# A change to a kernel

A Trainium2 kernel in raw Bass. Each change is traced through the code before it is run; then its result is given, and at the end why.

## The inputs

From the reference program:

~~~python
kernel_name = 'mk_vit_tower_cls_d2_tok_img1024_r4_108501'
~~~

The reference program's inputs, by name, type and shape:

~~~text
x: float32 [8, 1, 512, 256]
cls_tok: float32 [1, 1, 256]
L0_tok_w_qkv: float32 [768, 256]
L0_tok_b_qkv: float32 [768]
L0_tok_w_out: float32 [256, 256]
L0_tok_b_out: float32 [256]
L0_attn_W_alpha_w: float32 [256, 256]
L0_attn_W_alpha_b: float32 [256]
L0_attn_W_B_w: float32 [256, 256]
L0_attn_W_B_b: float32 [256]
L0_attn_W_C_w: float32 [256, 256]
L0_attn_W_C_b: float32 [256]
L0_attn_D_param: float32 [256]
L0_attn_ln_w: float32 [256]
L0_attn_ln_b: float32 [256]
L0_ffn_w1: float32 [1024, 256]
L0_ffn_conv_w: float32 [1024, 1, 3]
L0_ffn_conv_b: float32 [1024]
L0_ffn_w2: float32 [256, 1024]
L1_attn_W_in: float32 [1024, 256]
L1_attn_conv_w: float32 [512, 1, 4]
L1_attn_conv_b: float32 [512]
L1_attn_A_log: float32 [512, 16]
L1_attn_W_dt: float32 [512, 64]
L1_attn_b_dt: float32 [512]
L1_attn_W_B: float32 [16, 256]
L1_attn_W_C: float32 [16, 256]
L1_attn_W_out: float32 [256, 512]
L1_ffn_w_gate: float32 [1024, 256]
L1_ffn_w_up: float32 [1024, 256]
L1_ffn_w_down: float32 [256, 1024]
~~~

## The kernel

This version passes the check below. Parts that the changes do not touch are left out, as marked.

~~~python
from contextlib import ExitStack
import numpy as np
import concourse.bass as bass
from concourse import mybir
F32 = mybir.dt.float32
BF16 = mybir.dt.bfloat16
ALU = mybir.AluOpType
ACT = mybir.ActivationFunctionType
AX_X = mybir.AxisListType.X
RADD = bass.bass_isa.ReduceOp.add
B, S, D = 8, 512, 256
T = S + 1
P = 128
KT = D // P
H, HD = 16, 16
HG = 4
NG = H // HG
QT = S // P
HID = 1024
HT = HID // P
DI, NS, DTR = 512, 16, 64
DT = DI // P
PAIR = 2
# ... lines 24 to 27 left out
SPLIT = T // 2 + 1
CHUNKS = ((0, P), (P, P), (SPLIT, P), (SPLIT + P, P), (2 * P, 1))
BANK = 512
ROWS_MAX = 6 * HD
KROWS = ROWS_MAX + 3
# ... lines 33 to 35 left out
_n = 0
for _name, _k in (("bq", 2), ("bk", 2), ("bo", 2), ("lnw", 2), ("lnb", 2), ("ba", 2), ("bB", 2), ("bC", 2),
                  ("Dp", 2), ("cls", 2), ("cw", 3 * HT), ("cb", HT), ("mw", 4 * DT), ("mb", DT), ("bdt", DT),
                  ("alog", DT * NS)):
    VEC[_name] = _n
# ... lines 41 to 47 stand in the diff
def tile_count(shared, p, c):
    mine = [k for k in range(HT) if (k in shared) == (c in shared)]
    return p * len(mine) + mine.index(c) + 1
Q_STEPS = (3, 3, 4, 5)
GU_ORDER = ["G0", "G1"] + [n for c in range(HT - 2) for n in (f"G{c + 2}", f"U{c}")] + [f"U{HT - 2}", f"U{HT - 1}"]
def plan_fills():
# ... lines 54 to 60 left out
    def quantiser(q):
        each(f"T{q}")
        each(f"I{q}", f"S{q}")
# ... lines 64 to 107 left out
UNITS = {k: i for i, k in enumerate(plan_units())}
def build(nc, x, w, scratch, out):
    with ExitStack() as ctx:
        def sb(name, shape, dt=F32):
            return ctx.enter_context(nc.sbuf_tensor(name, shape, dt))
        signals = []
        def signal(name):
            signals.append(ctx.enter_context(nc.semaphore(name)))
            return signals[-1]
        wq = sb("wq", [P, KT, D]); wk = sb("wk", [P, KT, D]); wv = sb("wv", [P, KT, D])
        bv = sb("bv", [P, D])
        wo = sb("wo", [P, NG, D])
        wa = sb("wa", [P, KT, D]); wB = sb("wB", [P, KT, D]); wC = sb("wC", [P, KT, D])
        w1 = sb("w1", [P, KT, HID], BF16); w2 = sb("w2", [P, HT, D], BF16)
        wg = sb("wg", [P, KT, HID], BF16); wu = sb("wu", [P, KT, HID], BF16); wd = sb("wd", [P, HT, D], BF16)
        wx = sb("wx", [P, KT, DI]); wz = sb("wz", [P, KT, DI])
        wdt = sb("wdt", [DTR, DI])
        wbc = sb("wbc", [P, KT, 96])
        wout = sb("wout", [P, DT, D])
# ... lines 127 to 132 stand in the diff
        eps = sb("eps", [P, 1]); eps_sq = sb("eps_sq", [P, 1])
        wsum = sb("wsum", [P, 8]); wtot = sb("wtot", [P, 8]); wscale = sb("wscale", [P, 8])
        winv = sb("winv", [P, 8])
        tok = sb("tok", [P, PAIR, 5, len(CHUNKS)])
        hres = sb("hres", [P, PAIR, KT, T])
        onorm = sb("onorm", [P, NG, S])
        osb = sb("osb", [P, S]); lsum = sb("lsum", [P, S])
        negmax = sb("negmax", [P, HG * QT]); nm_rest = sb("nm_rest", [P, HG * QT])
        nm_parts = sb("nm_parts", [P, 96], BF16)
        nm_rows = sb("nm_rows", [96, P], BF16)
        bcp = sb("bcp", [96, PAIR, T + 1], BF16)
        big = sb("big", [P, 2 * (2 * HT * T + 16)])
        mid = sb("mid", [P, PAIR * 4 * DT * T])
        probs = big[:, 0:2 * HG * QT * S].rearrange("p (b j k q) -> p b j k q", b=2, j=HG, k=QT)
        qkf = big[:, 0:PAIR * 4 * S].rearrange("p (b t q) -> p b t q", b=PAIR, t=4)
        mb = mid[:, 0:H * S].bitcast(BF16)
        q_stack = mb[:, 0:H * S].rearrange("p (h q) -> p h q", h=H)
        k_stack = mb[:, H * S:2 * H * S].rearrange("p (h q) -> p h q", h=H)
        vaug = mid[:, H * S:H * S + PAIR * QT * H * 32].rearrange("p (b k h e) -> p b k h e", b=PAIR, k=QT, h=H)
        o_ = H * S + PAIR * QT * H * 32
        parts = [t[:, o:o + 3 * 2 * S].bitcast(BF16).rearrange("p (c t q) -> p c t q", c=3, t=4)
# ... lines 154 to 156 left out
        def big8(p, n):
            o = p * 2 * W8 + n * W8
            return big[:, o:o + W8].rearrange("p (c t) -> p c t", c=HT)
        def big_un(p):
            o = p * 2 * W8
            return big[:, o:o + KT * T].rearrange("p (c t) -> p c t", c=KT)
        def big_sq(p):
            o = p * 2 * W8 + KT * T
            return big[:, o:o + KT * T].rearrange("p (c t) -> p c t", c=KT)
        def big4(p, n):
            o = p * 2 * W8 + 2 * KT * T + n * DT * T
            return big[:, o:o + DT * T].rearrange("p (c t) -> p c t", c=DT)
# ... lines 169 to 172 left out
            o = p * 4 * DT * T + n * T
            return mid[:, o:o + T]
        def mid4(p, n):
            o = p * 4 * DT * T + n * DT * T
            return mid[:, o:o + DT * T].rearrange("p (c t) -> p c t", c=DT)
# ... lines 178 to 190 stand in the diff
            o = s * 2 * BANK + BANK - SPLIT
            return psum[0:rows, o:o + T]
        def flat_slot(name, p):
            s, _ = FILLS[name, p]
            return psum[:, s * 2 * BANK:s * 2 * BANK + BANK]
        def chunk(name, p, c):
            s, _ = FILLS[name, p]
            bank = psum[:, s * 2 * BANK:s * 2 * BANK + len(CHUNKS) * P].rearrange("p (c m) -> p c m", m=P)
            return bank[:, c]
        def unit(key):
            b = UNITS[key] % 3
            return psum[:, b * BANK:(b + 1) * BANK]
        def st_unit(v):
# ... lines 204 to 215 stand in the diff
        weights_in = ctx.enter_context(nc.semaphore("weights_in"))
        raw_in = ctx.enter_context(nc.semaphore("raw_in"))
        setup_pool = ctx.enter_context(nc.semaphore("setup_pool"))
        setup_dve = ctx.enter_context(nc.semaphore("setup_dve"))
        setup_act = ctx.enter_context(nc.semaphore("setup_act"))
# ... lines 221 to 228 left out
        pads = signal("pads")
# ... lines 230 to 274 left out
        z_silu = signal("z_silu")
        bc_split = signal("bc_split")
        sp_pre = signal("sp_pre")
        sp_act = signal("sp_act")
        sp_round = signal("sp_round")
        sp_sum = signal("sp_sum")
        dt_ready = signal("dt_ready")
# ... lines 282 to 287 stand in the diff
        scanned = signal("scanned")
        hc_ready = signal("hc_ready")
        y_summed = signal("y_summed")
        gated = signal("gated")
# ... lines 292 to 348 left out
        def _(sp):
# ... lines 350 to 362 left out
            sp.wait_ge(setup_dve, SETUP_DVE)
# ... lines 364 to 410 left out
        def _(pe):
# ... lines 412 to 414 left out
            with pe.Fori(0, TURNS) as i:
# ... lines 416 to 422 left out
                def fill(name, p, products, rows=P):
                    slot_free(name, p)
                    o = slot(name, p, rows)
                    for a, b in ((0, SPLIT), (SPLIT, T)):
                        for n, (lhs, rhs) in enumerate(products):
                            mm = nc.tensor.matmul(o[:, a:b], lhs, rhs[:, a:b], start=(n == 0),
# ... lines 429 to 446 left out
                def token_maxima(q):
                    for p in range(PAIR):
                        pe.wait_ge(absmax_part, q_of(q, p))
                        slot_free(f"T{q}", p)
                        for c, (t0, n) in enumerate(CHUNKS):
                            mm = nc.tensor.transpose(chunk(f"T{q}", p, c)[0:n, :], mid1(p, 6)[:, t0:t0 + n], ident[:, :])
                        mm.then_inc(full[FILLS[f"T{q}", p][0]], 1)
                def token_rows(q):
                    for p in range(PAIR):
                        for name, which, step in (("I", 2, q_inverse(q, p)), ("S", 3, q_step(q, p, Q_STEPS[q]))):
# ... lines 457 to 459 left out
                            for c, (t0, n) in enumerate(CHUNKS):
                                mm = nc.tensor.matmul(o[:, t0:t0 + n], tok[0:n, p, which, c:c + 1].broadcast_to([n, P]),
                                                      ident[0:n, 0:n], start=True, stop=True)
                            mm.then_inc(full[FILLS[f"{name}{q}", p][0]], 1)
                for p in range(PAIR):
                    pe.wait_ge(x_in[p], i * 16 + 16)
                    for name, wt, c in (("q0", wq, 0), ("q1", wq, 1), ("k0", wk, 0), ("k1", wk, 1)):
                        slot_free(name, p)
                        for k in range(KT):
                            mm = nc.tensor.matmul(flat_slot(name, p), wt[:, k, c * P:(c + 1) * P], xin[:, p, k],
                                                  start=(k == 0), stop=(k == KT - 1))
                        mm.then_inc(full[FILLS[name, p][0]], 1)
                    for c in range(2):
                        slot_free(f"v{c}", p)
                        o = flat_slot(f"v{c}", p).rearrange("p (t e) -> p t e", t=2)
                        for t in range(2):
                            q0 = (2 * c + t) * P
                            for k in range(KT):
                                mm = nc.tensor.matmul(o[:, t], xin[:, p, k, q0:q0 + P], wv[:, k],
# ... lines 479 to 490 left out
                    nc.tensor.matmul(unit(("S", h, t)), q_stack[0:ROWS_MAX, h % H, t * P:(t + 1) * P],
                                                  k_stack[0:ROWS_MAX, h % H, :], start=True, stop=True).then_inc(
                                                      unit_full, 1)
                def shifted(h, t):
# ... lines 495 to 499 left out
                    mm = nc.tensor.matmul(st_unit(v)[:, t % 2], k_stack[0:KROWS, h % H, t * P:(t + 1) * P],
                                          q_stack[0:KROWS, h % H, :], start=True, stop=True)
                    if t % 2:
                        mm.then_inc(st_full, 1)
                def values(g, t):
# ... lines 505 to 508 left out
                    for j in range(HG):
                        mm = nc.tensor.matmul(pv_bank[32 * j:32 * j + 32, :], vaug[:, g // NG, t, HG * (g % NG) + j],
                                              probs[:, g % 2, j, t], start=(t == 0), stop=(t == QT - 1))
                    if t == QT - 1:
                        mm.then_inc(pv_done, 1)
                def project(p, c):
                    pe.wait_ge(o_normed, NG * (p + 1))
                    unit_ready(("O", p, c))
                    for g in range(NG):
                        mm = nc.tensor.matmul(unit(("O", p, c)), wo[:, g, c * P:(c + 1) * P], onorm[:, g],
                                              start=(g == 0), stop=(g == NG - 1))
                    mm.then_inc(unit_full, 1)
# ... lines 521 to 571 left out
                for p in range(PAIR):
                    for c in range(DT):
                        fill(f"x{c}", p, [(wx[:, k, c * P:(c + 1) * P], big_un(p)[:, k]) for k in range(KT)])
                for p in range(PAIR):
                    for c in range(DT):
# ... lines 577 to 621 stand in the diff
                layer_norm(4, lambda p: hres[:, p])
                token_maxima(2)
                token_rows(2)
                for p in range(PAIR):
                    pe.wait_ge(q_ready, q_of(2, p))
                    for name in GU_ORDER:
                        wt, c = (wg if name[0] == "G" else wu), int(name[1])
# ... lines 629 to 639 left out
        def _(act):
            def run(o, a, func, **kw):
                return nc.scalar.activation(o, a, func, **kw)
# ... lines 643 to 645 left out
            act.wait_ge(setup_dve, 1)
            run(aneg[:, :], vec[:, VEC["alog"]:VEC["alog"] + DT * NS], ACT.Exp).then_inc(setup_act, 1)
            act.wait_ge(setup_dve, SETUP_DVE)
            with act.Fori(0, TURNS) as i:
                act.wait_ge(turn_start, i + 1)
                act.nop(nofuse=True)
                def copy_rows(q):
                    for p in range(PAIR):
                        for n, name in enumerate(("I", "S")):
                            wait_full(act, f"{name}{q}", p)
                            run(mid1(p, 8 + n), slot(f"{name}{q}", p), ACT.Copy).then_inc(rows_copied, 1)
                def layer_norm(q):
                    for p in range(PAIR):
# ... lines 659 to 661 left out
                        run(sq, xc, ACT.Square).then_inc(ln_squared, 1)
# ... lines 663 to 667 left out
                def rstd(n, name, row, **kw):
                    for p in range(PAIR):
                        wait_full(act, name, p)
                        run(mid1(p, row), slot(name, p), ACT.Ln, **kw).then_inc(ln_rstd, 1)
                    for p in range(PAIR):
                        act.wait_ge(ln_rstd, 2 * PAIR * n + p + 1)
                        run(mid1(p, row), mid1(p, row), ACT.Exp, scale=-0.5).then_inc(ln_rstd, 1)
                load_ln_exp()
                for p in range(PAIR):
                    for c, name in enumerate(("q0", "q1", "k0", "k1")):
                        bias = col("bq" if c < 2 else "bk", c % 2)
                        wait_full(act, name, p)
                        run(qkf[:, p, c], flat_slot(name, p), ACT.Identity, bias=bias).then_inc(qk_f32, 1)
                        run(parts[p][:, 0, c], flat_slot(name, p), ACT.Identity, bias=bias).then_inc(qk_high, 1)
                act.wait_ge(qk_rest, 3 * PAIR)
                act.wait_ge(full[FILLS["v1", PAIR - 1][0]], FILLS["v1", PAIR - 1][1] + 1)
                for s in range(LAG_ST, STEPS + 2):
                    h = s - LAG_ST
                    r, k = divmod(s - LAG_PV - HG + 1, HG)
                    for u in range(2):
# ... lines 688 to 696 left out
                        if r >= 0 and k == 0 and u == 1:
# ... lines 698 to 700 left out
                            run(osb[:, :], pv_bank, ACT.Copy).then_inc(o_copied, 1)
                    if r >= 0 and k == 1:
# ... lines 703 to 705 left out
                        run(onorm[:, r % NG], lsum[:, :], ACT.Ln).then_inc(l_inverse, 1)
                        act.wait_ge(l_inverse, 2 * r + 1)
                        run(onorm[:, r % NG], onorm[:, r % NG], ACT.Exp, scale=-1.0).then_inc(l_inverse, 1)
# ... lines 709 to 715 left out
                act.wait_ge(pads, 4)
                for p in range(PAIR):
                    for c in range(KT):
                        wait_full(act, f"a{c}", p)
                        run(mid2(p, 3)[:, c, 1:T], slot(f"a{c}", p)[:, 1:T], ACT.Sigmoid, bias=col("ba", c)).then_inc(
                            alpha_ready, 1)
                    for c in range(KT):
                        wait_full(act, f"u{c}", p)
                        run(mid2(p, 4)[:, c], slot(f"u{c}", p), ACT.Identity, bias=col("bB", c)).then_inc(u_ready, 1)
# ... lines 725 to 728 left out
                for s in range(PAIR * HT + 5):
                    p, c = divmod(s, HT)
                    if s < PAIR * HT and c in POOL_F:
                        wait_full(act, f"f{c}", p)
                        run(big8(p, 0)[:, c], slot(f"f{c}", p), ACT.Copy).then_inc(f_copied, 1)
# ... lines 734 to 739 left out
                    if 0 <= p < PAIR:
                        act.wait_ge(f_tap2, HT * p + c + 1)
                        run(big8(p, 1)[:, c], big8(p, 1)[:, c], ACT.Silu).then_inc(f_silu, 1)
# ... lines 743 to 745 left out
                for p in range(PAIR):
                    for c in range(DT):
                        wait_full(act, f"d{c}", p)
                        run(mid4(p, 2)[:, c], slot(f"d{c}", p), ACT.Identity, bias=col("bdt", c)).then_inc(sp_pre, 1)
                    act.wait_ge(sp_pre, DT * (p + 1))
                    run(mid4(p, 3), mid4(p, 2), ACT.Abs).then_inc(sp_act, 1)
                def first_tap(p, c):
                    wait_full(act, f"x{c}", p)
                    run(mid4(p, 0)[:, c], slot(f"x{c}", p), ACT.Identity, bias=col("mb", c),
                                  scale=col("mw", 4 * c + 3)).then_inc(m_tap0, 1)
                for p in range(PAIR):
                    act.wait_ge(sp_act, p + 1)
                    run(mid4(p, 3), mid4(p, 3), ACT.Exp, scale=-1.0).then_inc(sp_act, 1)
                for p in range(PAIR):
# ... lines 760 to 762 left out
                    run(big4(p, 0), mid4(p, 3), ACT.Ln, bias=1.0).then_inc(sp_act, 1)
                nc.scalar.preload_act_table(ACT.Silu)
                for c in range(DT):
                    first_tap(1, c)
                    act.wait_ge(m_tap, 3 * c + 3)
                    run(mid4(0, 0)[:, c], mid4(0, 0)[:, c], ACT.Silu).then_inc(m_silu, 1)
                for c in range(DT):
                    wait_full(act, f"z{c}", 0)
                    run(mid4(0, 1)[:, c], slot(f"z{c}", 0), ACT.Silu).then_inc(z_silu, 1)
                    act.wait_ge(m_tap, 3 * (DT + c) + 3)
                    run(mid4(1, 0)[:, c], mid4(1, 0)[:, c], ACT.Silu).then_inc(m_silu, 1)
                for c in range(DT):
# ... lines 775 to 795 stand in the diff
                for s in range(PAIR * HT + 2):
                    p, c = divmod(s, HT)
                    if s < PAIR * HT and c in POOL_G:
                        wait_full(act, f"G{c}", p)
                        run(big8(p, 0)[:, c], slot(f"G{c}", p), ACT.Copy).then_inc(g_copied, 1)
                    p, c = divmod(s - 2, HT)
                    if p >= 0:
                        act.wait_ge(g_pool if c in POOL_G else g_dve, tile_count(POOL_G, p, c))
                        run(big8(p, 0)[:, c], big8(p, 0)[:, c], ACT.Silu).then_inc(g_silu, 1)
# ... lines 805 to 809 left out
        def _(dve):
# ... lines 811 to 813 left out
            def over_channels(row, tiles=KT):
                return row.unsqueeze(1).broadcast_to([P, tiles, T])
            V.memset(eps[:, :], EPS).then_inc(setup_dve, 1)
            V.memset(eps_sq[:, :], EPS * EPS).then_inc(setup_dve, 1)
            V.memset(mean_w[:, :], 1.0 / D).then_inc(setup_dve, 1)
            V.memset(nm_parts[:, :], 0.0).then_inc(setup_dve, 1)
            V.memset(wsum[:, :], 0.0).then_inc(setup_dve, 1)
            V.memset(tok[:, :, :, :], 1.0).then_inc(setup_dve, 1)
# ... lines 822 to 830 stand in the diff
                done += 1
            dve.wait_ge(setup_pool, SETUP_POOL + 1)
            affine2(wscale[:, :], wtot[:, :], 1.0 / (HID * D), 1e-5, ALU.mult, ALU.max).then_inc(setup_dve, 1)
            done += 1
            dve.wait_ge(setup_dve, done)
            V.reciprocal(winv[:, :], wscale[:, :]).then_inc(setup_dve, 1)
            done += 1
            dve.wait_ge(setup_dve, done)
            for n, raw in enumerate(raws):
                affine2(raw, raw, winv[:, n:n + 1], ROUND, ALU.mult, ALU.add).then_inc(setup_dve, 1)
            done += len(raws)
            dve.wait_ge(setup_dve, done)
            for raw in raws:
                affine2(raw, raw, ROUND, 1.0, ALU.subtract, ALU.min).then_inc(setup_dve, 1)
            done += len(raws)
            dve.wait_ge(setup_dve, done)
            for (t, _), raw in zip(raw_w, raws):
                affine2(t[:, :, :].rearrange("p k c -> p (k c)"), raw, -1.0, None, ALU.max).then_inc(setup_dve, 1)
            done += len(raws)
            dve.wait_ge(setup_act, 1)
            affine2(aneg[:, :], aneg[:, :], -1.0, None, ALU.mult).then_inc(setup_dve, 1)
            assert done + 1 == SETUP_DVE
            dve.wait_ge(weights_in, 16 * n_plain)
            dve.wait_ge(setup_dve, SETUP_DVE)
            with dve.Fori(0, TURNS) as i:
                dve.wait_ge(turn_start, i + 1)
                dve.nop(nofuse=True)
                def layer_norm(q, stream):
# ... lines 859 to 863 left out
                    for p in range(PAIR):
                        dve.wait_ge(ln_rstd, 2 * PAIR * q + PAIR + p + 1)
                        o = mid2(p, 1) if q == 0 else xc[p]
                        V.tensor_tensor(o, xc[p], over_channels(mid1(p, 14)), ALU.mult).then_inc(ln_normed, 1)
                    if q == 0:
                        for p in range(PAIR):
                            dve.wait_ge(ln_rstd, 3 * PAIR + p + 1)
                            V.tensor_tensor(xc[p], xc[p], over_channels(mid1(p, 15)), ALU.mult).then_inc(ln_normed, 1)
# ... lines 872 to 874 left out
                def scales(q, p):
# ... lines 876 to 878 left out
                    V.tensor_reduce(m[:, 0:n_full], chunk(f"T{q}", p, slice(0, n_full)), AX_X, ALU.max).then_inc(
                        token_max, 1)
                    V.tensor_reduce(m[0:1, n_full:], chunk(f"T{q}", p, n_full)[0:1, :], AX_X, ALU.max).then_inc(
# ... lines 882 to 901 left out
                def quantise(q, p, a, y, o, tiles):
                    dve.wait_ge(rows_copied, 2 * q_of(q, p) - 1)
                    n = DVE_TILES if tiles == HT else tiles
                    V.tensor_tensor(y[:, 0:n], a[:, 0:n], over_channels(mid1(p, 8), n), ALU.mult).then_inc(q_scaled, 1)
                    dve.wait_ge(q_scaled, q_of(q, p))
                    if n < tiles:
                        affine2(o[:, 0:n], y[:, 0:n], ROUND, ROUND, ALU.add, ALU.subtract).then_inc(q_first, 1)
                        dve.wait_ge(pool_scaled, PAIR * (q // 2) + p + 1)
                    rest = slice(n if n < tiles else 0, tiles)
                    affine2(o[:, rest], y[:, rest], ROUND, ROUND, ALU.add, ALU.subtract).then_inc(q_ready, 1)
# ... lines 912 to 947 left out
                    V.tensor_reduce(negmax[:, k:k + 1], unit(("S", h, t)), AX_X, ALU.max,
                                    negate=True).then_inc(unit_free, 1)
# ... lines 950 to 964 left out
                for s in range(STEPS + 2):
# ... lines 966 to 982 left out
                    if s in (O_STEP, O_STEP + 1, STEPS + 1):
                        p = 0 if s <= O_STEP + 1 else 1
                        for c in (range(KT) if p else (s - O_STEP,)):
                            dve.wait_ge(unit_full, UNITS["O", p, c] + 1)
                            affine2(hres[:, p, c, 1:T], unit(("O", p, c)), col("bo", c), None, ALU.add).then_inc(
                                unit_free, 1)
                layer_norm(0, lambda p: hres[:, p])
                for p in range(PAIR):
                    dve.wait_ge(alpha_ready, 2 * p + 2)
                    dve.wait_ge(u_ready, 2 * p + 2)
                    V.tensor_tensor_scan(
                        mid2(p, 5).rearrange("p c t -> p (c t)"), mid2(p, 3).rearrange("p c t -> p (c t)"),
                        mid2(p, 4).rearrange("p c t -> p (c t)"), 0.0, ALU.mult, ALU.add).then_inc(l0_scanned, 1)
                for p in range(PAIR):
                    for c in range(KT):
                        wait_full(dve, f"c{c}", p)
                        V.scalar_tensor_tensor(out=hres[:, p, c], in0=slot(f"c{c}", p), scalar=col("bC", c),
                                                          in1=hres[:, p, c], op0=ALU.add, op1=ALU.add).then_inc(
                                                              h1_part, 1)
                    for c in range(KT):
                        dve.wait_ge(h1_part, 2 * p + c + 1)
                        V.scalar_tensor_tensor(out=hres[:, p, c], in0=mid2(p, 0)[:, c], scalar=col("Dp", c),
                                                           in1=hres[:, p, c], op0=ALU.mult, op1=ALU.add).then_inc(
# ... lines 1006 to 1014 left out
                for s in range(PAIR * HT + 4):
                    p, c = divmod(s, HT)
                    if s < PAIR * HT and c not in POOL_F:
                        dve.wait_ge(rows_copied, 2 * q_of(0, p))
                        wait_full(dve, f"f{c}", p)
                        V.tensor_tensor(big8(p, 0)[:, c], slot(f"f{c}", p), mid1(p, 9), ALU.mult).then_inc(f_dve, 1)
                    p, c = divmod(s - 2, HT)
                    if 0 <= p < PAIR:
                        hd, acc = big8(p, 0)[:, c], big8(p, 1)[:, c]
                        dve.wait_ge(f_mid, HT * p + c + 1)
                        V.scalar_tensor_tensor(out=acc[:, 1:T], in0=hd[:, 0:T - 1], scalar=col("cw", 3 * c),
                                                         in1=acc[:, 1:T], op0=ALU.mult, op1=ALU.add).then_inc(f_tap1, 1)
                    p, c = divmod(s - 3, HT)
                    if 0 <= p < PAIR:
                        hd, acc = big8(p, 0)[:, c], big8(p, 1)[:, c]
                        dve.wait_ge(f_tap1, HT * p + c + 1)
                        V.scalar_tensor_tensor(out=acc[:, 0:T - 1], in0=hd[:, 1:T], scalar=col("cw", 3 * c + 2),
                                                         in1=acc[:, 0:T - 1], op0=ALU.mult, op1=ALU.add).then_inc(
# ... lines 1033 to 1044 left out
                for p in range(PAIR):
                    ps, dst = slot("bc", p, 96), bcp[:, p, 0:T]
                    r1, r2 = big_sq(p)[0:96, 0], big_sq(p)[0:96, 1]
                    wait_full(dve, "bc", p)
                    V.tensor_copy(dst, ps).then_inc(bc_split, 1)
                    dve.wait_ge(bc_split, 6 * p + 1)
                    V.tensor_tensor(r1, ps, dst, ALU.subtract).then_inc(bc_split, 1)
                    dve.wait_ge(bc_split, 6 * p + 2)
                    V.tensor_copy(dst[32:64], r1[32:64]).then_inc(bc_split, 1)
                    V.tensor_copy(dst[64:96], r1[64:96]).then_inc(bc_split, 1)
                    dve.wait_ge(bc_split, 6 * p + 4)
# ... lines 1056 to 1061 stand in the diff
                for p in range(PAIR):
                    for c in range(DT):
                        k = DT * p + c
                        dve.wait_ge(m_tap0, k + 1)
                        xp, acc = slot(f"x{c}", p), mid4(p, 0)[:, c]
                        for n in range(1, 4):
                            if n > 1:
                                dve.wait_ge(m_tap, 3 * k + n - 1)
                            V.scalar_tensor_tensor(out=acc[:, n:T], in0=xp[:, 0:T - n], scalar=col("mw", 4 * c + 3 - n),
                                                            in1=acc[:, n:T], op0=ALU.mult, op1=ALU.add).then_inc(
                                                                m_tap, 1)
                for p in range(PAIR):
                    flat = mid4(p, 2).rearrange("p c t -> p (c t)")
                    dve.wait_ge(sp_sum, 2 * p + 2)
                    V.scalar_tensor_tensor(out=flat, in0=flat, scalar=0.0,
                                                       in1=big4(p, 1).rearrange("p c t -> p (c t)"),
                                                       op0=ALU.max, op1=ALU.add).then_inc(dt_ready, 1)
                dve.wait_ge(dt_ready, PAIR)
                def spread(k):
# ... lines 1081 to 1103 stand in the diff
                        wait_full(dve, f"w{c}", p)
                        V.tensor_tensor(hres[:, p, c], hres[:, p, c], slot(f"w{c}", p), ALU.add).then_inc(h3_ready, 1)
                layer_norm(4, lambda p: hres[:, p])
                for p in range(PAIR):
# ... lines 1108 to 1113 left out
                for s in range(PAIR * HT + 3):
                    p, c = divmod(s, HT)
                    if s < PAIR * HT and c not in POOL_G:
                        dve.wait_ge(rows_copied, 2 * q_of(2, p))
                        wait_full(dve, f"G{c}", p)
                        V.tensor_tensor(big8(p, 0)[:, c], slot(f"G{c}", p), mid1(p, 9), ALU.mult).then_inc(g_dve, 1)
                    p, c = divmod(s - 3, HT)
                    if p >= 0:
                        wait_full(dve, f"U{c}", p)
                        dve.wait_ge(g_silu, HT * p + c + 1)
                        V.tensor_tensor(big8(p, 1)[:, c], slot(f"U{c}", p), big8(p, 0)[:, c], ALU.mult).then_inc(
# ... lines 1125 to 1138 left out
        def _(pool):
            G = nc.gpsimd
            G.memset(ident[:, :], 0.0).then_inc(setup_pool, 1)
            G.memset(sel[:, :], 0.0).then_inc(setup_pool, 1)
            pool.wait_ge(setup_pool, 2)
            G.affine_select(out=ident[:, :], in_=ident[:, :], compare_op=ALU.not_equal, fill=1.0, base=0,
                            pattern=[[-1, P]], channel_multiplier=1).then_inc(setup_pool, 1)
            for c in range(3):
                pool.wait_ge(setup_pool, 3 + c)
                G.affine_select(out=sel[:, :], in_=sel[:, :], compare_op=ALU.not_equal, fill=1.0, base=-32 * c,
                                pattern=[[-1, 32]], channel_multiplier=1).then_inc(setup_pool, 1)
            pool.wait_ge(setup_dve, 12)
            G.partition_all_reduce(wtot[:, :], wsum[:, :], P, RADD).then_inc(setup_pool, 1)
            pool.wait_ge(setup_dve, SETUP_DVE)
            with pool.Fori(0, TURNS) as i:
                pool.wait_ge(turn_start, i + 1)
                pool.nop(nofuse=True)
                G.memset(k_stack[ROWS_MAX:KROWS, :, :], 1.0).then_inc(pads, 1)
                pool.wait_ge(pads, 1)
                G.memset(vaug[:, :, :, :, HD:32].rearrange("p b k h e -> p (b k h) e"), 1.0).then_inc(pads, 1)
                for g in range(NGRP):
                    pool.wait_ge(l_inverse, 2 * g + 2)
                    r = onorm[:, g % NG]
                    G.tensor_tensor(lsum[:, :], lsum[:, :], r, ALU.mult).then_inc(o_steps, 1)
                    pool.wait_ge(o_steps, 3 * g + 1)
                    G.tensor_scalar(lsum[:, :], lsum[:, :], -1.0, 2.0, ALU.mult, ALU.add).then_inc(o_steps, 1)
                    G.tensor_tensor(r, osb[:, :], r, ALU.mult).then_inc(o_steps, 1)
                    pool.wait_ge(o_steps, 3 * g + 3)
                    G.tensor_tensor(r, r, lsum[:, :], ALU.mult).then_inc(o_normed, 1)
                for p in range(PAIR):
                    if p == 0:
                        pool.wait_ge(pv_done, NGRP)
                    G.memset(mid2(p, 3)[:, :, 0:1], 0.0).then_inc(pads, 1)
                for p in range(PAIR):
                    pool.wait_ge(rows_copied, 2 * q_of(0, p))
                    for c in POOL_F:
                        pool.wait_ge(f_copied, tile_count(POOL_F, p, c))
                        G.tensor_tensor(big8(p, 0)[:, c], big8(p, 0)[:, c], mid1(p, 9), ALU.mult).then_inc(f_pool, 1)
                for p in range(PAIR):
                    pool.wait_ge(rows_copied, 2 * q_of(1, p) - 1)
                    G.tensor_tensor(
                        big8(p, 0)[:, DVE_TILES:], big8(p, 1)[:, DVE_TILES:],
                        mid1(p, 8).unsqueeze(1).broadcast_to([P, HT - DVE_TILES, T]), ALU.mult).then_inc(pool_scaled, 1)
                for p in range(PAIR):
                    e, u1 = mid4(p, 3), big4(p, 1)
                    pool.wait_ge(sp_round, p + 1)
                    G.tensor_tensor(u1, e, u1, ALU.subtract).then_inc(sp_sum, 1)
                    pool.wait_ge(sp_act, 2 * PAIR + p + 1)
                    pool.wait_ge(sp_sum, 2 * p + 1)
                    G.tensor_tensor(u1, big4(p, 0), u1, ALU.add).then_inc(sp_sum, 1)
                for p in range(PAIR):
# ... lines 1190 to 1207 stand in the diff
                    for c in POOL_G:
                        pool.wait_ge(g_copied, tile_count(POOL_G, p, c))
                        G.tensor_tensor(big8(p, 0)[:, c], big8(p, 0)[:, c], mid1(p, 9), ALU.mult).then_inc(g_pool, 1)
                for p in range(PAIR):
                    pool.wait_ge(rows_copied, 2 * q_of(3, p) - 1)
                    G.tensor_tensor(
                        big8(p, 0)[:, DVE_TILES:], big8(p, 1)[:, DVE_TILES:],
                        mid1(p, 8).unsqueeze(1).broadcast_to([P, HT - DVE_TILES, T]), ALU.mult).then_inc(pool_scaled, 1)
# ... lines 1216 to 1268 left out
~~~

## The check

Each version is built for the chip and then run in the instruction-level simulator with its race detector on. The run must end, and the outputs must be finite and agree with the reference within bounds. A version can fail by a data race, a semaphore race, a deadlock, NaN or inf, wrong values, a read of memory that it has not written, or a refusal by the build. The simulator fills memory that was never written with NaN and refuses most reads of bytes that still belong to an earlier tile. The race detector takes semaphore waits and drains, with what follows from them, as order. Queue order serves between TensorE's matmuls and transposes, except in the row-tile case below; on another engine it does not order a compute instruction's write after an earlier compute instruction's read, whatever the distance. It also counts as data races, when nothing orders them, two engines on one PSUM bank and 32-partition quadrant, reads included; two matmuls from different row tiles of one tiling mode into one bank and quadrant; and two Pool instructions in which different Q7 cores both read or both write the same 16 partitions, the cores being counted from each operand's start partition. A wait on an engine's compute instruction covers its earlier compute instructions. Most reads of SBUF or PSUM bytes last written under another tensor's name are refused, padding included.

## Change 1, to the kernel above

~~~diff
--- before.py
+++ after.py
@@ -41,7 +41,7 @@
     _n += _k
 NVEC = _n
 SETUP_POOL = 6
-SETUP_DVE = 7 + 5 + 2 + 15 + 1
+SETUP_DVE = 8 + 5 + 2 + 15 + 1
 DVE_TILES = 5
 POOL_F = (1, 2, 4, 5, 7)
 POOL_G = (0, 2, 3, 5, 6)
@@ -127,6 +127,11 @@
         vec = sb("vec", [P, NVEC])
         aneg = sb("aneg", [P, DT * NS])
         sel = sb("sel", [96, 32], BF16)
+        ones96 = sb("ones96", [96, P], BF16)
+        bc0 = sb("bc0", [96, PAIR, 32], BF16)
+        first = sb("first", [P, PAIR, 32])
+        b0 = sb("b0", [P, PAIR, NS, DT])
+        bxc0 = sb("bxc0", [P, PAIR, NS]); s0 = sb("s0", [P, PAIR])
         ident = sb("ident", [P, P])
         identb = sb("identb", [P, P], BF16)
         mean_w = sb("mean_w", [P, P])
@@ -178,13 +183,13 @@
         def mid_bf(p, n, c):
             o = p * 4 * DT * T + n * KT * T
             return mid[:, o:o + c * T // 2 + c % 2].bitcast(BF16)[:, 0:c * T].rearrange("p (c t) -> p c t", c=c)
-        W4 = DT * T
+        W4 = DT * S
         def st(n, i):
-            o = ((0, 2, 5)[n] + i % (2, 3, 2)[n]) * W4
+            o = (0, 3)[n] * W4 + i % (3, 2)[n] * W4
             return big[:, o:o + W4].rearrange("p (c t) -> p c t", c=DT)
         def c_row(i):
-            o = 7 * W4 + (i % 2) * T
-            return big[:, o:o + T]
+            o = 5 * W4 + (i % 2) * S
+            return big[:, o:o + S]
         psum = ctx.enter_context(nc.psum_tensor("psum", [P, 8 * BANK], F32))
         def slot(name, p, rows=P):
             s, _ = FILLS[name, p]
@@ -204,12 +209,12 @@
             o = (3 + 2 * (v % 2)) * BANK
             return psum[:, o:o + 2 * BANK].rearrange("p (k q) -> p k q", k=2)
         pv_bank = psum[:, 7 * BANK:8 * BANK]
-        Y0 = 254
-        y_psum = psum[:, Y0:Y0 + W4]
-        Y_CUTS = [0] + [k * BANK - Y0 for k in range(1, 5)] + [W4]
-        B0 = 6 * BANK - SPLIT
-        b_psum = psum[:, B0:B0 + T]
-        c_psum = psum[:, 7 * BANK:8 * BANK]
+        y_psum = psum[:, 0:4 * BANK].rearrange("p (c t) -> p c t", c=DT)
+        c_psum = psum[:, 6 * BANK:7 * BANK]
+        b_psum = psum[:, 7 * BANK:8 * BANK]
+        def a_psum(j):
+            o = (4 + j % 2) * BANK
+            return psum[:, o:o + BANK]
         turn_start = ctx.enter_context(nc.semaphore("turn_start"))
         pe_done, act_done, dve_done, pool_done = (
             ctx.enter_context(nc.semaphore(f"{n}_done")) for n in ("pe", "act", "dve", "pool"))
@@ -282,6 +287,10 @@
         dtx_ready = signal("dtx_ready")
         b_spread = signal("b_spread")
         c_spread = signal("c_spread")
+        bc_first = signal("bc_first")
+        first_full = signal("first_full")
+        first_copied = signal("first_copied")
+        first_state = signal("first_state")
         decay = signal("decay")
         c_copied = signal("c_copied")
         b_used = signal("b_used")
@@ -577,45 +586,44 @@
                         fill(f"z{c}", p, [(wz[:, k, c * P:(c + 1) * P], big_un(p)[:, k]) for k in range(KT)])
                 pe.wait_ge(z_silu, DT * PAIR)
                 pe.wait_ge(bc_split, 6 * PAIR)
-                def spread_row(k, r, o0, a, b):
-                    return nc.tensor.matmul(psum[:, o0:o0 + b - a], sel[:, r:r + 1].broadcast_to([96, P]),
-                                            bcp[:, k // NS, a:b], start=True, stop=True)
+                pe.wait_ge(bc_first, 1)
+                nc.tensor.matmul(c_psum[:, 0:PAIR * 32], ones96[:, :], bc0[:, :, :].rearrange("p b r -> p (b r)"),
+                                 start=True, stop=True).then_inc(first_full, 1)
+                def spread_row(k, r, o):
+                    return nc.tensor.matmul(o, sel[:, r:r + 1].broadcast_to([96, P]), bcp[:, k // NS, 1:T],
+                                            start=True, stop=True)
                 def spread_b(k):
                     if k:
                         pe.wait_ge(b_used, k)
-                    for a, b in ((0, SPLIT), (SPLIT, T)):
-                        mm = spread_row(k, k % NS, B0 + a, a, b)
-                    mm.then_inc(b_spread, 1)
-                def spread_c(k, part):
-                    if k or part:
-                        pe.wait_ge(c_copied, 2 * k + part)
-                    a, b = ((0, SPLIT), (SPLIT, T))[part]
-                    spread_row(k, NS + k % NS, 7 * BANK, a, b).then_inc(c_spread, 1)
-                for k in range(2):
-                    spread_b(k)
-                    spread_c(k, 0)
-                    spread_c(k, 1)
+                    spread_row(k, k % NS, b_psum).then_inc(b_spread, 1)
+                def spread_c(k):
+                    if k:
+                        pe.wait_ge(c_copied, k)
+                    else:
+                        pe.wait_ge(first_copied, 1)
+                    spread_row(k, NS + k % NS, c_psum).then_inc(c_spread, 1)
+                spread_b(0)
+                spread_b(1)
+                spread_c(0)
+                spread_c(1)
                 spread_b(2)
-                spread_b(3)
                 for k in range(PAIR * NS):
                     n = k % NS
-                    if k + 2 < PAIR * NS:
-                        spread_c(k + 2, 0)
                     pe.wait_ge(hc_ready, k + 1)
                     if n == 0 and k:
                         pe.wait_ge(gated, k // NS)
-                    flat = st(2, k).rearrange("p c t -> p (c t)")
-                    for m, (a, b) in enumerate(zip(Y_CUTS, Y_CUTS[1:])):
-                        mm = nc.tensor.matmul(y_psum[:, a:b], ident[:, :], flat[:, a:b],
-                                              start=(n == 0), stop=(n == NS - 1))
-                        if m == 1 and k + 2 < PAIR * NS:
-                            spread_c(k + 2, 1)
-                        if m == 2 and k + 4 < PAIR * NS:
-                            spread_b(k + 4)
+                    for c in range(DT):
+                        mm = nc.tensor.matmul(y_psum[:, c], ident[:, :], st(1, k)[:, c], start=(n == 0),
+                                              stop=(n == NS - 1))
+                        if c == 0 and k + 2 < PAIR * NS:
+                            spread_c(k + 2)
+                        if c == 2 and k + 3 < PAIR * NS:
+                            spread_b(k + 3)
                     mm.then_inc(y_summed, 1)
                 pe.wait_ge(gated, PAIR)
-                pe.wait_ge(c_copied, 2 * NS * PAIR)
+                pe.wait_ge(c_copied, NS * PAIR)
                 pe.wait_ge(b_used, NS * PAIR)
+                pe.wait_ge(scanned, DT * NS * PAIR)
                 for p in range(PAIR):
                     for c in range(KT):
                         fill(f"w{c}", p, [(wout[:, k, c * P:(c + 1) * P], mid4(p, 0)[:, k]) for k in range(DT)])
@@ -775,21 +783,24 @@
                     wait_full(act, f"z{c}", 1)
                     run(mid4(1, 1)[:, c], slot(f"z{c}", 1), ACT.Silu).then_inc(z_silu, 1)
                 load_ln_exp()
+                act.wait_ge(first_full, 1)
+                run(first[:, :, :].rearrange("p b r -> p (b r)"), c_psum[:, 0:PAIR * 32], ACT.Copy).then_inc(
+                    first_copied, 1)
                 act.wait_ge(dt_ready, PAIR)
-                act.wait_ge(pads, 6)
+                act.wait_ge(bc_split, 6 * PAIR)
                 for p in range(PAIR):
                     for n in range(NS):
                         k = NS * p + n
-                        if k >= 2:
-                            act.wait_ge(scanned, k - 1)
                         for c in range(DT):
-                            run(st(0, k)[:, c, 1:T], mid4(p, 2)[:, c, 1:T], ACT.Exp,
+                            j = DT * k + c
+                            if j >= 2:
+                                act.wait_ge(scanned, j - 1)
+                            run(a_psum(j), mid4(p, 2)[:, c, 1:T], ACT.Exp,
                                          scale=aneg[:, c * NS + n:c * NS + n + 1]).then_inc(decay, 1)
                         if k >= 2:
                             act.wait_ge(hc_ready, k - 1)
-                        for part, (a, b) in enumerate(((0, SPLIT), (SPLIT, T))):
-                            act.wait_ge(c_spread, 2 * k + part + 1)
-                            run(c_row(k)[:, a:b], c_psum[:, 0:b - a], ACT.Copy).then_inc(c_copied, 1)
+                        act.wait_ge(c_spread, k + 1)
+                        run(c_row(k), c_psum, ACT.Copy).then_inc(c_copied, 1)
                 layer_norm(4)
                 nc.scalar.preload_act_table(ACT.Silu)
                 copy_rows(2)
@@ -822,9 +833,10 @@
             dve.wait_ge(setup_pool, 1)
             dve.wait_ge(setup_pool, SETUP_POOL)
             V.tensor_copy(identb[:, :], ident[:, :]).then_inc(setup_dve, 1)
+            V.memset(ones96[:, :], 1.0).then_inc(setup_dve, 1)
             dve.wait_ge(raw_in, 16 * len(raw_w))
             raws = [big[:, n * raw_n:(n + 1) * raw_n] for n in range(len(raw_w))]
-            done = 7
+            done = 8
             dve.wait_ge(setup_dve, done)
             for n, raw in enumerate(raws):
                 V.tensor_reduce(wsum[:, n:n + 1], raw, AX_X, ALU.add, apply_absolute_value=True).then_inc(setup_dve, 1)
@@ -1056,6 +1068,9 @@
                     V.tensor_tensor(r2[64:96], r1[64:96], dst[64:96], ALU.subtract).then_inc(bc_split, 1)
                     dve.wait_ge(bc_split, 6 * p + 5)
                     V.tensor_copy(dst[64:96], r2[64:96]).then_inc(bc_split, 1)
+                dve.wait_ge(bc_split, 6 * PAIR)
+                V.tensor_tensor(bc0[:, :, :], sel[:, :].unsqueeze(1).broadcast_to([96, PAIR, 32]),
+                                bcp[:, :, 0:1].broadcast_to([96, PAIR, 32]), ALU.mult).then_inc(bc_first, 1)
                 for p in range(PAIR):
                     dve.wait_ge(sp_act, PAIR + p + 1)
                     affine2(big4(p, 1), mid4(p, 3), 1.0, 1.0, ALU.add, ALU.subtract).then_inc(sp_round, 1)
@@ -1081,23 +1096,39 @@
                     dve.wait_ge(b_spread, k + 1)
                     if k >= 3:
                         dve.wait_ge(hc_ready, k - 2)
-                    V.tensor_tensor(st(1, k), mid4(k // NS, 3), over_channels(b_psum, DT), ALU.mult).then_inc(b_used, 1)
+                    V.tensor_tensor(st(0, k), mid4(k // NS, 3)[:, :, 1:T],
+                                    b_psum.unsqueeze(1).broadcast_to([P, DT, S]), ALU.mult).then_inc(b_used, 1)
                 def gate(p):
                     dve.wait_ge(y_summed, NS * (p + 1))
-                    V.tensor_tensor(mid4(p, 0), y_psum.rearrange("p (c t) -> p c t", c=DT), mid4(p, 1),
-                                             ALU.mult).then_inc(gated, 1)
+                    V.tensor_tensor(mid4(p, 0)[:, :, 1:T], y_psum, mid4(p, 1)[:, :, 1:T], ALU.mult).then_inc(gated, 1)
+                dve.wait_ge(first_copied, 1)
+                for p in range(PAIR):
+                    V.tensor_tensor(bxc0[:, p], first[:, p, 0:NS], first[:, p, NS:2 * NS], ALU.mult).then_inc(
+                        first_state, 1)
+                dve.wait_ge(first_state, PAIR)
+                V.tensor_reduce(s0[:, :], bxc0[:, :, :], AX_X, ALU.add).then_inc(first_state, 1)
                 dve.wait_ge(dtx_ready, PAIR)
+                dve.wait_ge(first_state, PAIR + 1)
+                for p in range(PAIR):
+                    x0 = mid4(p, 3)[:, :, 0]
+                    V.tensor_tensor(b0[:, p], x0.unsqueeze(1).broadcast_to([P, NS, DT]),
+                                    first[:, p, 0:NS].unsqueeze(2).broadcast_to([P, NS, DT]), ALU.mult).then_inc(
+                                        first_state, 1)
+                    V.scalar_tensor_tensor(out=mid4(p, 0)[:, :, 0], in0=x0, scalar=s0[:, p:p + 1],
+                                           in1=mid4(p, 1)[:, :, 0], op0=ALU.mult, op1=ALU.mult).then_inc(first_state, 1)
+                dve.wait_ge(first_state, 3 * PAIR + 1)
                 spread(0)
                 for k in range(PAIR * NS):
+                    p, n = divmod(k, NS)
                     if k + 1 < PAIR * NS:
                         spread(k + 1)
-                    if k % NS == 1 and k > NS:
-                        gate(k // NS - 1)
-                    dve.wait_ge(decay, DT * (k + 1))
+                    if n == 1 and p:
+                        gate(p - 1)
                     dve.wait_ge(b_used, k + 1)
-                    flat = st(1, k).rearrange("p c t -> p (c t)")
-                    V.tensor_tensor_scan(flat, st(0, k).rearrange("p c t -> p (c t)"), flat, 0.0,
-                                                    ALU.mult, ALU.add).then_inc(scanned, 1)
+                    for c in range(DT):
+                        dve.wait_ge(decay, DT * k + c + 1)
+                        V.tensor_tensor_scan(st(0, k)[:, c], a_psum(DT * k + c), st(0, k)[:, c], b0[:, p, n, c:c + 1],
+                                             ALU.mult, ALU.add).then_inc(scanned, 1)
                 gate(PAIR - 1)
                 for p in range(PAIR):
                     for c in range(KT):
@@ -1190,18 +1221,14 @@
                     pool.wait_ge(dt_ready, p + 1)
                     pool.wait_ge(m_silu, DT * (p + 1))
                     G.tensor_tensor(mid4(p, 3), mid4(p, 2), mid4(p, 0), ALU.mult).then_inc(dtx_ready, 1)
-                    if p == PAIR - 1:
-                        pool.wait_ge(z_silu, DT * PAIR)
-                        for k in range(2):
-                            G.memset(st(0, k)[:, :, 0:1], 0.0).then_inc(pads, 1)
                 for p in range(PAIR):
                     for n in range(NS):
                         k = NS * p + n
-                        pool.wait_ge(scanned, k + 1)
-                        pool.wait_ge(c_copied, 2 * k + 2)
+                        pool.wait_ge(scanned, DT * (k + 1))
+                        pool.wait_ge(c_copied, k + 1)
                         if k >= 2:
                             pool.wait_ge(y_summed, k - 1)
-                        G.tensor_tensor(st(2, k), st(1, k), c_row(k).unsqueeze(1).broadcast_to([P, DT, T]), ALU.mult).then_inc(
+                        G.tensor_tensor(st(1, k), st(0, k), c_row(k).unsqueeze(1).broadcast_to([P, DT, S]), ALU.mult).then_inc(
                             hc_ready, 1)
                 for p in range(PAIR):
                     pool.wait_ge(rows_copied, 2 * q_of(2, p))
~~~

### Trace

1. The diff, in order.
- Constants: `SETUP_DVE` goes from 7+5+2+15+1 = 30 to 8+5+2+15+1 = 31.
- SBUF: new `ones96`, `bc0`, `first`, `b0`, `bxc0`, `s0`.
- Layout: `W4` becomes DT*S = 2048; `st(0,·)` has 3 slots, `st(1,·)` 2 slots, `c_row` 2 rows of 512, all in `big`.
- PSUM: `y_psum` in banks 0-3, `a_psum(j)` in banks 4 and 5, `c_psum` in bank 6, `b_psum` in bank 7.
- Semaphores: new `bc_first`, `first_full`, `first_copied`, `first_state`.
- PE: first-token matmul, whole-row spreads, y sums per bank, a wait on `scanned`.
- ACT: copy of `first`; Exp into `a_psum`; one copy per C row.
- DVE setup: a memset of `ones96`, `done = 8`.
- DVE turn: `bc0`, first-token products, scans per channel tile.
- Pool: pad memsets of `st(0,k)` removed, thresholds rescaled.

2. Space in `big`: it has 2*(2*8*513+16) = 16448 floats. `st(0)` covers 0..6144, `st(1)` 6144..10240, `c_row` 10240..11264. All are inside. The new tensors total about 256+128+256+512+128+8 bytes per partition, roughly 1.3 KB, against a smaller loss elsewhere.

3. Removed Pool block: it waited `z_silu` and gave pads 5 and 6. Does `st(0,0)` now overwrite `big_un(0)` while z fills still read it? DVE `spread(0)` waits `b_spread` 1, which PE issues after `pe.wait_ge(z_silu, DT * PAIR)`. Closed. `c_row(0)` overlaps `big4(1,0)` and possibly the tail of `r2`; ACT waits `dt_ready` 2 and `bc_split` 12, which cover Pool's and DVE's reads. Closed.

4. First token. `bc0` = sel times column 0 of `bcp`, after `dve.wait_ge(bc_split, 6 * PAIR)`. `ones96` [96,128] against [96,64] sums the three bf16 parts, giving `first[:, p, r]` on all 128 partitions. The matmul writes bank 6 after `z_silu` 8, which implies that all `m_tap` reads of x slots finished, because ACT waits `m_tap` before each last SiLU. ACT copies after `first_full`; `spread_c(0)` waits `first_copied`. Closed.

5. State at t = 0: `b0[p,n,c]` = dtx0[c]*B0[n], passed as the scan's initial value; y0 = dtx0 * sum(B0*C0) * z0. `mid4(p,3)` is guarded by `dtx_ready` 2, and z by the `first_copied` chain. `first_state` counts 2, then 3, then 3+4 = 7 = 3*PAIR+1. The old scan began each channel from decay 0 at t = 0, so the values agree. Column 0 of `mid4(p,0)` is written after Pool's read, and PE reads it after `gated` 2, a later DVE instruction. Closed.

6. Steady loop, k=0. DVE `spread(0)` needs `b_spread` 1, and `spread_b(1)` needs `b_used` 1. DVE `spread(1)` then gives `b_used` 2. ACT fills a_psum(0), a_psum(1); j=2 waits `scanned` 1, j=3 waits 2. `c_copied` 1 follows `c_spread` 1. Pool waits `scanned` 4 and `c_copied` 1, giving `hc_ready` 1. No cycle appears.

7. Middle, k=15..17. PE at k=15 issues `spread_c(17)` after `c_copied` 17, which needs ACT k=16, whose scans come before the gate at DVE k=17. `spread_b(18)` waits `b_used` 18, from `spread(17)` at DVE k=16. DVE k=17 runs `spread(18)` on `b_spread` 19, then `gate(0)` on `y_summed` 16. PE k=16 waits `gated` 1. Last: k=31 issues no spreads; `scanned` ends at 128 = DT*NS*PAIR. No deadlock.

8. Reuse. `st(0,k)` with k≥3 waits `hc_ready` k-2, Pool's k-3 read. `st(1,k)` waits `y_summed` k-1, PE's k-2 read. `c_row(k)` waits `hc_ready` k-1. `a_psum(j)` waits `scanned` j-1, that is scan j-2. ACT and DVE work in banks 4/5 while PE stays in 0-3, 6 and 7. The skill page "PSUM — Partial Sum Buffer" asks for guarding by bank and quadrant, and these waits do that. Each y group has its own bank, so one start does not clear another's bits. One PSUM input per DVE scan is legal.

9. Setup counts. DVE increments before the reduces: eps, eps_sq, mean_w, nm_parts, wsum, tok = 6; identb 7; `V.memset(ones96[:, :], 1.0).then_inc(setup_dve, 1)` = 8. The five reduces `V.tensor_reduce(wsum[:, n:n + 1], raw, ...)` (w1, w2, wg, wu, wd, matching the 5 and the 15 in `SETUP_DVE`) now bring 9, 10, 11, 12, 13. DVE's own counts use `done` and follow to 31. Who else names an absolute value? ACT's `wait_ge(setup_dve, 1)` needs no particular later instruction: `vec` is a DMA load. Pool has `pool.wait_ge(setup_dve, 12)` and then `G.partition_all_reduce(wtot[:, :], wsum[:, :], P, RADD)`.

10. Does 12 still cover all of `wsum`? Before the change 7+5 = 12 was the fifth reduce. Now 12 is the fourth, n=3. The fifth writes `wsum[:, 4:5]` with increment 13. Pool's operand is all eight columns, including column 4. No diff hunk touches the 12. Does another wait order them? Pool's previous waits are on `setup_pool` only. DVE's next wait, `dve.wait_ge(setup_pool, SETUP_POOL + 1)`, comes after the fifth reduce and holds only DVE. Pool can therefore start while the fifth reduce over `raw` is running. The write and read of column 4 are unordered on every schedule, and Pool would normally see the memset's 0.0 there, spoiling wd's scale as well.

11. Weighing. The turn code holds up at the places traced. The setup fault comes first, before any turn: column 4 of `wsum` is written by DVE at increment 13 and read by Pool after 12. The wrong scale would show only later in the outputs, so the race detector should meet it first. The forecast is a data race between the fifth reduce and `partition_all_reduce`.

Verdict before the run: it fails with a data race (chance of passing: 3 in 100).

### Result

The version failed with a data race.

~~~text
RaceCondition: Single-core race (core 0)
READ(wsum) without proper synchronization with prior op WRITE(wsum) which is DVE instruction #13, but this READ is only synchronized with DVE instructions through #12.
Prior Instruction I-3130 : DVE TensorReduce out=[dt.float32@wsum_set+4:[[8, 128], [1, 1]]] in=[dt.float32@big_set+8192:[[16448, 128], [1, 2048]]] op=AluOpType.add axis=AxisListType.X apply_absolute_value=True  update:S[setup_dve]++1
Current Instruction I-4491 :  PL PartitionAllReduce wait:S[setup_dve]>=12 out=[dt.float32@wtot_set:[[8, 128], [1, 8]]] in=[dt.float32@wsum_set:[[8, 128], [1, 8]]] isa_opcode=240 verify=True op_name=PartitionAllReduce _channels=128 _reduce_op=ReduceOp.add  update:S[setup_pool]++1
~~~

## Trying a fix

Steps 9 and 10 found this: DVE instruction #13 in the message is the fifth reduce, writing `wsum` column 4, while Pool's `setup_dve>=12` stops at the fourth. The repair raises that literal to 13; no other printed wait holds a stale setup count.

~~~diff
--- before.py
+++ after.py
@@ -1179,5 +1179,5 @@
                 G.affine_select(out=sel[:, :], in_=sel[:, :], compare_op=ALU.not_equal, fill=1.0, base=-32 * c,
                                 pattern=[[-1, 32]], channel_multiplier=1).then_inc(setup_pool, 1)
-            pool.wait_ge(setup_dve, 12)
+            pool.wait_ge(setup_dve, 13)
             G.partition_all_reduce(wtot[:, :], wsum[:, :], P, RADD).then_inc(setup_pool, 1)
             pool.wait_ge(setup_dve, SETUP_DVE)
~~~

Eight increments precede the reduces and five come from them, so 13 covers every column of `wsum`. DVE raises the semaphore to 14 only after waiting for Pool's all-reduce, so neither a deadlock nor an uncounted increment arises. The remaining risk is a fault in the turn code that the setup race hid: bank reuse around `a_psum`, or values of the first token. The printed waits and counts there appear sound, so passing is likely. Chance of passing: 88 in 100.

The patched version passed the check.

The run confirms that waiting for 13 removes the race and that the rest of the change passes in the simulator; it was not run on a chip. The patch cures the fault: Pool now waits for the last `wsum` reduce and no later DVE instruction. It gives up no part of the change, only the early start of the all-reduce, which was itself the fault. The printed lines show no other place to mend.

## Why change 1 failed

The race detector's rule decides the case: a wait on an engine's compute instruction covers that instruction and its earlier compute instructions, not a later one. Where no other wait orders the two, a threshold must therefore reach the last producer that its reader depends on. Before the change the fifth reduce was itself the twelfth increment, so the literal 12 covered every column of `wsum`.

A chip could be harmed too (not run). The Trainium skill ("Trainium Architecture — The Big Picture") states that engines run in parallel and synchronise only through semaphores, so Pool can sum the memset's 0.0 or a partly written column. Column 4 of `wscale` and `winv` would then be wrong, and with it the weight quantised with `winv[:, 4:5]`.

The trace in hindsight. The forecast was right, by the real cause. Steps 9 and 10 decided it.

One side remark is false: step 2's "against a smaller loss elsewhere". The diff removes no SBUF tensor; the new ones add 256+128+256+512+128+8 = 1288 bytes and nothing offsets them.

Step 10's tie of column 4 to `wd` rests on the left-out `raw_w` list; the message confirms only `wsum_set+4`. Its "normally see" 0.0 is a guess about timing.

The failing result shows the setup race only. The patched version, which keeps the turn code, settles the questions of deadlock, races and values in steps 3 to 8 for the simulator.

To carry over. When an increment is inserted early in a semaphore's sequence, recount every wait on that semaphore in every engine's block, including literal thresholds that the diff leaves alone, against the last producer each must cover.
